# A change to a kernel

A Trainium2 kernel in Tile. Each change is traced through the code before it is run; then its result is given, and at the end why.

## The inputs

From the reference program:

~~~python
kernel_name = 'mk_conv_preact_d4_conv_nchw32_c1f305'
~~~

The reference program's inputs, by name, type and shape:

~~~text
x: float32 [8, 32, 256, 256]
L0_conv_w1r: float32 [32, 32, 32, 32]
L0_conv_w1i: float32 [32, 32, 32, 32]
L0_conv_w2r: float32 [32, 32, 32, 32]
L0_conv_w2i: float32 [32, 32, 32, 32]
L0_conv_bias: float32 [1, 32, 1, 1]
L1_conv_kernel: float32 [5, 5]
L2_conv_weight_ih: float32 [96, 96]
L2_conv_bias_ih: float32 [96]
L2_conv_weight_hh: float32 [96, 32]
L2_conv_bias_hh: float32 [96]
L3_conv_W: float32 [32, 160, 1, 1]
L3_conv_b: float32 [32]
~~~

## The kernel

This version passes the check below. Parts that the changes do not touch are left out, as marked.

~~~python
from contextlib import ExitStack
import numpy as np
import concourse.bass as bass
import concourse.tile as tile
from concourse import mybir
from concourse._compat import with_exitstack
F32 = mybir.dt.float32
AF = mybir.ActivationFunctionType
ALU = mybir.AluOpType
AX = mybir.AxisListType
PSUM = bass.MemoryType.PSUM
DRAM = bass.MemoryType.DRAM
P = 128
B, C, H, W = 8, 32, 256, 256
NG = 16
KM = 32
EPS = 1e-5
BIG = 3.0e38
AFTER = mybir.DependencyInfo(mybir.DependencyClass.Sync, mybir.DependencyReason.DATA)
A = 4
Q = H // A
NT = 9
TS = 28
ORDER = tuple(8 * i + 2 * g + c for i in range(C // 8) for c in range(2) for g in range(4))
BLOCKS = (8, 0, 1, 2, 3, 4, 5, 6, 7)
class Consts:
    pass
def load_consts(tc, pool, d):
    nc = tc.nc
    k = Consts()
    for name in ("sign", "sel", "msel", "fw", "gw", "eh", "ident", "ident32", "pair", "valid", "conv"):
        t = pool.tile(list(d[name].shape), F32, name=f"c_{name}")
        nc.sync.dma_start(out=t, in_=d[name])
        setattr(k, name, t)
    k.mean = pool.tile([P, P], F32, name="c_mean")
    nc.vector.memset(k.mean, 1.0 / (2 * H * W))
    k.dc = pool.tile([P, P], F32, name="c_dc")
    nc.vector.memset(k.dc, 0.0)
    nc.vector.memset(k.dc[0:1], 1.0 / (H * W))
    k.ones = pool.tile([P, P], F32, name="c_ones")
    nc.vector.memset(k.ones, 1.0)
    k.mhalf = pool.tile([P, NG], F32, name="c_mhalf")
    nc.vector.memset(k.mhalf, -0.5)
    return k
def finish_stats(tc, pool, psum, k, mv, n, lhsT, tag, ptag="stat", pbufs=1):
    nc = tc.nc
    sq = pool.tile([P, n], F32, name=f"sq_{tag}", tag=f"sq_{tag}")
    nc.vector.tensor_tensor(sq, mv[:, :, 0], mv[:, :, 0], ALU.mult)
    nc.vector.tensor_tensor(mv[:, :, 1], mv[:, :, 1], sq, ALU.add)
    ps = psum.tile([P, n, 2], F32, name=f"stat_{tag}", tag=ptag, bufs=pbufs)
    nc.tensor.matmul(ps, lhsT=lhsT, rhs=mv, start=True, stop=True)
    st = pool.tile([P, n, 2], F32, name=f"st_{tag}", tag=f"st_{tag}")
    nc.vector.tensor_copy(st, ps)
    sq2 = pool.tile([P, n], F32, name=f"sq2_{tag}", tag=f"sq2_{tag}")
    nc.vector.tensor_tensor(sq2, st[:, :, 0], st[:, :, 0], ALU.mult)
    ve = pool.tile([P, n], F32, name=f"ve_{tag}", tag=f"ve_{tag}")
# ... lines 57 to 60 left out
def forward_and_mix(tc, k, d, smd, xmean):
    nc = tc.nc
    CH = 4
    NK = C // CH
    HB = H // 32
    KC = 4
    AHEAD = 7
    SLICES = 4
    HW = float(H * W)
    with ExitStack() as ctx:
        one = ctx.enter_context(tc.tile_pool(name="m1", bufs=1))
        wp = ctx.enter_context(tc.tile_pool(name="mw", bufs=1))
        xf = one.tile([P, 2, B, KM, KM], F32, name="xf")
        wts = {}
        def load_weights(q, wp):
            wts[q] = wp.tile([P, KM, KC, C], F32, name=f"wt_{q}", tag="wt")
            nc.sync.dma_start(out=wts[q].rearrange("p y j o -> p (y j o)"), in_=d["wm"][q])
        with ExitStack() as inner:
            fwd = inner.enter_context(tc.tile_pool(name="a1c", bufs=1))
            xp = inner.enter_context(tc.tile_pool(name="a1x", bufs=AHEAD))
            wk = inner.enter_context(tc.tile_pool(name="a1w", bufs=2))
            sm = inner.enter_context(tc.tile_pool(name="a1s", bufs=2))
            ps = inner.enter_context(tc.tile_pool(name="a1p", bufs=1, space=PSUM))
            fh = fwd.tile([P, 2, HB, P], F32, name="fh")
            nc.sync.dma_start(out=fh, in_=d["fh"])
            junk = [fwd.tile([P, 2, 2 * H], F32, name=f"junk_{i}") for i in range(2)]
            units = [(b, n) for b in range(B) for n in range(NK)]
            zero = fwd.tile([P, B], F32, name="zero")
            xs, ys, sps, squares, turned = {}, {}, {}, {}, {}
            def load(u):
                b, n = units[u]
                xs[u] = xp.tile([P, 2, CH, H], F32, name=f"xa_{u}", tag="xa")
                nc.sync.dma_start(out=xs[u].rearrange("p t c h -> p (t c h)"), in_=d["xt"][b, n])
            def over_columns(u):
                b, n = units[u]
                if n == 0:
                    ys[b] = wk.tile([P, NK, 2, HB, KM], F32, name=f"y_{b}", tag="y")
                    squares[b] = sm.tile([P, NG], F32, name=f"sq_{b}", tag="sq")
                xt = xs.pop(u)
                yp = ps.tile([P, 2, H], F32, name=f"yp_{u}", tag="yp", bufs=3)
# ... lines 101 to 119 left out
            def over_rows(b, i, lo=0, hi=NK):
                if b not in sps:
                    sps[b] = ps.tile([P, CH, 512], F32, name=f"sp_{b}", tag="sp")
# ... lines 123 to 134 left out
            def turn(b):
                sp = sps.pop(b)
                xb = wk.tile([P, KM, KM], F32, name=f"xb_{b}", tag="xb")
                nc.vector.transpose(
                    xb.rearrange("p y x -> p (y x)"),
                    sp[:, :, 0 : NK * KM].rearrange("p i (n y) -> p y n i", y=KM),
                )
                ex = sm.tile([P, 4, NG, 2], F32, name=f"ex_{b}", tag="ex")
                nc.vector.tensor_copy(ex, squares.pop(b).unsqueeze(1).unsqueeze(3).to_broadcast([P, 4, NG, 2]))
                nc.vector.tensor_copy(zero[:, b : b + 1], xb[:, 0, 0:1])
                turned[b] = xb, ex
            def statistics(b):
                xb, ex = turned[b]
                ms = ps.tile([P, 2], F32, name=f"ms_{b}", tag="st")
# ... lines 149 to 152 left out
                st = sm.tile([P, 3], F32, name=f"st_{b}", tag="st")
# ... lines 154 to 157 left out
                rs = sm.tile([P, 1], F32, name=f"rs_{b}", tag="rs")
# ... lines 159 to 161 left out
                turned[b] = xb, rs
            def normalise(b):
                xb, rs = turned.pop(b)
                xb = xb.rearrange("p y x -> p (y x)")
                nc.vector.tensor_scalar_mul(xb, xb, rs)
                nc.scalar.activation(xf[:, 0, b].rearrange("p y x -> p (y x)"), xb, AF.Copy, scale=k.sign)
                for s in range(2):
                    for ri in range(2):
                        r, r2 = 64 * s + 32 * ri, 64 * s + 32 * (1 - ri)
                        nc.gpsimd.dma_start(
                            out=xf[r : r + 32, 1, b].rearrange("p y x -> p (y x)"), in_=xb[r2 : r2 + 32]
                        )
            with tc.manual_schedule(engines=None):
# ... lines 175 to 199 left out
                by_group = fwd.tile([P, B, NG], F32, name="by_group")
# ... lines 201 to 206 left out
                xm = ps.tile([P, B, NG], F32, name="xm", tag="st")
                nc.tensor.matmul(xm, lhsT=k.ones, rhs=by_group, start=True, stop=True)
                nc.vector.tensor_copy(xmean, xm)
        wp2 = ctx.enter_context(tc.tile_pool(name="mw2", bufs=5))
        sp = ctx.enter_context(tc.tile_pool(name="ms", bufs=2))
        ps = ctx.enter_context(tc.tile_pool(name="mp", bufs=4, space=PSUM))
        NQ = KM // KC
        KY = KM // 2
        with tc.manual_schedule(engines=None):
            for q in range(1, 6):
                load_weights(q, wp2)
            for q in range(NQ):
# ... lines 219 to 221 left out
                mps = [
                    [ps.tile([P, 2 * B, 2, KY], F32, name=f"mp_{q}_{s}_{h}", tag=f"mp{s}") for h in range(2)]
# ... lines 224 to 236 left out
                for s in range(2):
                    sm = sp.tile([P, B, 2, KM], F32, name=f"sm_{q}_{s}", tag=f"sm{s}")
# ... lines 239 to 251 left out
def inverse_and_conv(tc, k, d, smd, xmean, x2d, stb):
    nc = tc.nc
    CH = 8
    G = CH // 2
    QP = Q + 2
    HW = float(H * W)
    BANKS = ((0, 2), (2, 6), (6, 9))
    PIECES = ((0, 3), (3, 6), (6, 9))
    BEFORE = ((0,), (2,), (4,), (6,), (7,), (8,), (), ())
    BEHIND = ((1,), (3,), (5,), (), (), (), (), ())
    with ExitStack() as ctx:
        one = ctx.enter_context(tc.tile_pool(name="a2c", bufs=1))
        xp = ctx.enter_context(tc.tile_pool(name="a2x", bufs=1))
        wk = ctx.enter_context(tc.tile_pool(name="a2w", bufs=2))
        sm = ctx.enter_context(tc.tile_pool(name="a2s", bufs=3))
        ps = ctx.enter_context(tc.tile_pool(name="a2p", bufs=1, space=PSUM))
        bias = one.tile([P, C], F32, name="bias0")
        nc.sync.dma_start(out=bias, in_=d["b0"].partition_broadcast(P))
        junk = one.tile([P, 16, Q], F32, name="junk")
        x1s = []
        for i in range(5):
            t = one.tile([P, NT, CH, QP], F32, name=f"x1_{i}")
# ... lines 274 to 278 left out
        def x1_of(u, ch):
            return x1s[(2 * u + ch) % 5][0]
        def pair_of(u, ch, g, lo, hi, q0=1, rows=slice(0, P)):
            return x1s[(2 * u + ch) % 5][1][rows, 2 * lo : 2 * hi, g, q0 : q0 + Q]
        def by_pair(t):
            return t.rearrange("p (k c g) -> p k c g", c=2, g=G)
        def twice(t, n):
            return t.rearrange("p (k g) -> p k g", g=G).unsqueeze(2).to_broadcast([P, n, 2, G])
        def load_spectrum(b):
            t = xp.tile([P, C, 2, KM], F32, name=f"spec_{b}", tag="spec")
            for ri in range(2):
                for ro in range(2):
                    nc.sync.dma_start(
                        out=t[64 * ri : 64 * ri + 64, :, ro], in_=smd[b, ri ^ ro].rearrange("s x o y -> (s x) o y")
                    )
            specs[b] = t
        def spectrum(b):
            t = specs[b]
            nc.vector.tensor_scalar_mul(t[64:128, :, 1], t[64:128, :, 1], -1.0)
            y0 = ps.tile([P, C], F32, name=f"y0_{b}", tag="st")
            nc.tensor.matmul(y0, lhsT=k.dc, rhs=t[:, :, 0, 0], start=True, stop=True)
            yb = sm.tile([P, C], F32, name=f"yb_{b}", tag="yb")
            nc.vector.tensor_tensor(yb, y0, bias, ALU.add)
            pairs = by_pair(yb)
            m1 = sm.tile([P, NG], F32, name=f"m1_{b}", tag="m1")
# ... lines 304 to 307 left out
            up = sm.tile([P, C], F32, name=f"dcu_{b}", tag="dcu")
# ... lines 309 to 312 left out
        def load(u, i):
            b, h = units[u]
            lo, hi = PIECES[i]
            for ch in range(2):
                t = xp.tile([P, hi - lo, CH, Q], F32, name=f"xb_{u}_{ch}_{i}", tag=f"xb{ch}{i}")
                nc.gpsimd.dma_start(
                    out=t.rearrange("p t c q -> p (t c q)"), in_=d["xl"][b, 2 * h + ch, :, lo * CH * Q : hi * CH * Q]
                )
                for p in range(lo, hi):
                    xs[u, ch, p] = t[:, p - lo]
        def begin(u):
            state[u] = dict(
                tt=wk.tile([P, A, CH, Q], F32, name=f"tt_{u}", tag="tt"),
                sq=sm.tile([P, 2, G, 2], F32, name=f"sq1_{u}", tag="sq1"),
                s1=sm.tile([P, 2, 4, 2, G], F32, name=f"s1_{u}", tag="s1"),
                r=[None, None],
            )
        def over_rows(u, c):
            b, h = units[u]
            tp = ps.tile([P, 2, H], F32, name=f"tp_{u}_{c}", tag="s")
# ... lines 333 to 342 left out
        def over_columns(u, p):
            tt = state[u]["tt"]
            ups = [ps.tile([P, CH * Q], F32, name=f"up_{u}_{p}_{ch}", tag="up", bufs=2) for ch in range(2)]
# ... lines 346 to 362 left out
        def squares(u, ch, n):
            lo, hi = ((0, 1), (1, NT))[n]
            for g in range(G):
                nc.scalar.activation(
                    junk[:, : 2 * (hi - lo)],
                    pair_of(u, ch, g, lo, hi),
                    AF.Square,
                    accum_out=state[u]["sq"][:, ch, g, n : n + 1],
                )
        def scale(u, ch):
            sq = state[u]["sq"]
            vp = ps.tile([P, G], F32, name=f"v1_{u}_{ch}", tag="st")
            for n in range(2):
                nc.tensor.matmul(vp, lhsT=k.valid[:, n, :], rhs=sq[:, ch, :, n], start=n == 0, stop=n == 1)
            ve = sm.tile([P, G], F32, name=f"ve1_{u}_{ch}", tag=f"ve1{ch}")
            nc.vector.tensor_scalar(ve, vp, 0.0, EPS, ALU.max, ALU.add)
            r = sm.tile([P, G], F32, name=f"r1_{u}_{ch}", tag=f"r1{ch}")
            nc.gpsimd.tensor_tensor(r, ve, k.mhalf[:, :G], ALU.pow)
            state[u]["r"][ch] = r
        def conv_within(u, ch, g):
            vps = []
            for lo, hi in BANKS:
                vp = ps.tile([P, 2 * (hi - lo), Q], F32, name=f"vp_{u}_{ch}_{g}_{lo}", tag="vp", bufs=4)
                nc.tensor.matmul(vp, lhsT=k.conv[:, 0:P], rhs=pair_of(u, ch, g, lo, hi), start=True, stop=False)
                vps.append(vp)
            return vps
        def conv_across(u, ch, g, vps):
            for (lo, hi), vp in zip(BANKS, vps):
                for r, o, q0 in ((slice(0, 64), slice(64, 128), 2), (slice(64, 128), slice(0, 64), 0)):
                    nc.tensor.matmul(
                        vp[o],
                        lhsT=k.conv[r, P : P + 64],
                        rhs=pair_of(u, ch, g, lo, hi, q0, r),
                        start=False,
                        stop=True,
                    )
            s1 = state[u]["s1"]
            srcs = ((0, 1, vps[0][:, 0:2]), (1, 2, vps[0][:, 2:4]), (2, 6, vps[1]), (6, 9, vps[2]))
            for n, (lo, hi, src) in enumerate(srcs):
                x = pair_of(u, ch, g, lo, hi)
                nc.vector.scalar_tensor_tensor(
                    x, src, state[u]["r"][ch][:, g : g + 1], x, ALU.mult, ALU.add, accum_out=s1[:, 0, n, ch, g : g + 1]
                )
        def squares2(u, ch, g):
            for n, (lo, hi) in enumerate(((0, 1), (1, 2), (2, 9))):
                nc.scalar.activation(
                    junk[:, : 2 * (hi - lo)],
                    pair_of(u, ch, g, lo, hi),
                    AF.Square,
                    accum_out=state[u]["s1"][:, 1, n, ch, g : g + 1],
                )
        def store(u, ch):
            b, h = units[u]
            c0 = 2 * CH * h + CH * ch
            for a in range(A):
                for p, t in enumerate(BLOCKS):
                    lo, hi = 0 if t == 0 else 2, 32 if t == NT - 1 else 30
                    nc.sync.dma_start(
                        out=x2d[b, a, c0 : c0 + CH, TS * t + lo : TS * t + hi].rearrange("c w q -> w c q"),
                        in_=x1_of(u, ch)[32 * a + lo : 32 * a + hi, p, :, 1 : 1 + Q],
                    )
        def statistics(u):
            b, h = units[u]
            s1 = state.pop(u)["s1"]
            n8 = 2 * G
            sp = ps.tile([P, 2, n8], F32, name=f"s2_{u}", tag="st")
            for kind in range(2):
                for n in range(4 - kind):
                    nc.tensor.matmul(
                        sp[:, kind],
                        lhsT=k.valid[:, 2 + min(n, 2), :],
                        rhs=s1[:, kind, n].rearrange("p c g -> p (c g)"),
                        start=n == 0,
                        stop=n == 3 - kind,
                    )
            st = sm.tile([P, 2, n8], F32, name=f"st2_{u}", tag="st2")
            nc.vector.tensor_copy(st, sp)
            ve = sm.tile([P, n8], F32, name=f"ve2_{u}", tag="ve2")
            nc.vector.tensor_tensor(ve, st[:, 0], st[:, 0], ALU.mult)
            nc.vector.tensor_tensor(ve, st[:, 1], ve, ALU.subtract)
            nc.vector.tensor_scalar(ve, ve, 0.0, EPS, ALU.max, ALU.add)
            nc.gpsimd.tensor_tensor(st[:, 1], ve, k.mhalf[:, :n8], ALU.pow)
            for kind in range(2):
                for a in range(A):
                    nc.vector.tensor_copy(
                        by_pair(stb[:, kind, b, a, 2 * CH * h : 2 * CH * (h + 1)]), twice(st[:, kind], 2)
                    )
        def transform(u, p, again):
            over_columns(u, p)
            if p == 0:
                for ch in range(2):
                    squares(u, ch, 0)
            if again < n:
                for i, (_, hi) in enumerate(PIECES):
                    if p == hi - 1:
                        load(again, i)
        n = len(units)
        with tc.manual_schedule(engines=None):
            load_spectrum(0)
            for i in range(3):
                load(0, i)
            spectrum(0)
            for u in range(2):
# ... lines 466 to 471 left out
            for ch in range(2):
                squares(0, ch, 1)
                scale(0, ch)
            for u in range(n):
                for g in range(2 * G):
# ... lines 477 to 484 left out
                    squares2(u, g // G, g % G)
                    if g == 1 and u > 0:
                        scale(u, 1)
                    if g == 2:
                        if u > 0:
                            statistics(u - 1)
                        if u % 2 == 0 and u + 2 < n:
                            spectrum(units[u + 2][0])
                    if g == G and u + 2 < n:
                        begin(u + 2)
                    if g >= G and u + 2 < n:
                        over_rows(u + 2, 2 * (g - G))
                    if g == 5 and u + 1 < n:
                        squares(u + 1, 0, 1)
                    if g == 7 and u % 2 and u + 3 < n:
                        load_spectrum(units[u + 3][0])
                    if g % G == G - 1:
                        store(u, g // G)
                if u + 1 < n:
                    scale(u + 1, 0)
                    squares(u + 1, 1, 1)
            statistics(n - 1)
def recurrence(tc, k, d, x2d, x3d, fwd, stb, mean1, mv3):
    nc = tc.nc
    WB = 8
    NB = W // WB
    NH = 4
    NC = 2
    BC = B // NC
    with ExitStack() as ctx:
        one = ctx.enter_context(tc.tile_pool(name="bc", bufs=1))
        blk = ctx.enter_context(tc.tile_pool(name="bb", bufs=2))
        wk = ctx.enter_context(tc.tile_pool(name="bw", bufs=2))
        ps = ctx.enter_context(tc.tile_pool(name="bp", bufs=1, space=PSUM))
        def rows(i):
            return slice(32 * i, 32 * i + 32)
        wih = one.tile([P, 3, 3, C], F32, name="wih")
        whh = one.tile([P, 3, C], F32, name="whh")
        wmain = one.tile([P, 3, P], F32, name="wmain")
        nc.vector.memset(wmain, 0.0)
        for i in range(A):
            nc.sync.dma_start(out=wih[rows(i)], in_=d["wihT"].rearrange("(t c) (g o) -> c t g o", t=3, g=3))
            nc.sync.dma_start(out=whh[rows(i)], in_=d["whhT"].rearrange("c (g o) -> c g o", g=3))
            for j in range(A):
                if abs(i - j) < 2 and (i, j) not in ((1, 2), (2, 1)):
                    t = i - j + 1
                    nc.sync.dma_start(
                        out=wmain[rows(i), :, rows(j)],
                        in_=d["wihT"][32 * t : 32 * t + 32].rearrange("c (g o) -> c g o", g=3),
                    )
        bih = one.tile([P, 3], F32, name="bih")
        bhh = one.tile([P, 3], F32, name="bhh")
        nc.sync.dma_start(out=bih, in_=d["bih"])
        nc.sync.dma_start(out=bhh, in_=d["bhh"])
        brz = one.tile([P, 3], F32, name="brz")
        nc.vector.tensor_tensor(brz[:, 0:2], bih[:, 0:2], bhh[:, 0:2], ALU.add)
        nc.vector.tensor_scalar_mul(brz[:, 2:3], brz[:, 1:2], -1.0)
        scp = ps.tile([P, 3, B], F32, name="scp", tag="r0")
        for kind in range(3):
            for b in range(B):
                nc.tensor.matmul(
                    scp[:, kind, b : b + 1],
                    lhsT=stb[:, kind, b].rearrange("p a c -> p (a c)"),
                    rhs=k.ident[:, 0:1],
                    start=True,
                    stop=True,
                )
        sc = one.tile([P, 3, B], F32, name="sc2")
        nc.vector.tensor_copy(sc, scp)
        nc.vector.tensor_copy(mean1, sc[:, 2])
        shift = one.tile([P, B], F32, name="shift2")
        nc.vector.scalar_tensor_tensor(shift, sc[:, 0], -1.0, sc[:, 1], ALU.mult, ALU.mult)
        hs = [[one.tile([P, BC, Q + 2], F32, name=f"hs_{x}_{i}") for i in range(NH)] for x in range(NC)]
        for t in hs[0] + hs[1]:
            nc.vector.memset(t, 0.0)
        bst = one.tile([P, B, NB, 6], F32, name="bst")
        raws, norms, psums = {}, {}, {}
        def load(bi):
            t = blk.tile([P, B, WB, Q], F32, name=f"xw_{bi}", tag="xw", bufs=4)
            nc.sync.dma_start(
                out=t.rearrange("p b w q -> p b (w q)"),
                in_=x2d[:, :, :, bi * WB : (bi + 1) * WB, :].rearrange("b a c w q -> (a c) b (w q)"),
            )
            raws[bi] = t
            norms[bi] = blk.tile([P, B, WB, Q], F32, name=f"xn_{bi}", tag="xn")
        def normalise(bi, b):
            ins = nc.scalar.activation(
                norms[bi][:, b], raws[bi][:, b], AF.Identity, bias=shift[:, b : b + 1], scale=sc[:, 1, b : b + 1]
            )
            if bi:
                tc.keep_in_program_order(ins)
        def mm(out, i, j, lhsT, rhs, start, stop):
            return nc.tensor.matmul(out[rows(j)], lhsT=lhsT, rhs=rhs[rows(i)], start=start, stop=stop)
        R, Z, N = 0, 1, 2
        GATES = ((R, "r"), (Z, "z"), (N, "ni"))
        CROSS = ((0, 3, 0, 0), (2, 2, 1, 1), (0, 1, 2, 1), (2, 0, 3, 2))
        def own(n, gate):
            w, x = divmod(n, NC)
            if w >= W:
                return
            key = ("r", "z", "nh")[gate]
            out = psums[n, key] = ps.tile([P, BC, Q], F32, name=f"{key}_{n}", tag=f"{key}{x}")
            cur = norms[w // WB][:, x * BC : (x + 1) * BC, w % WB, :]
            for i in range(A):
                mm(out, i, i, whh[rows(i), gate, :], cur, True, gate == N)
        sem = tc.alloc_semaphore("own_parts")
        sigz = {}
        def main(n, prev):
            for gate, key in GATES:
                if gate == N:
                    psums[n, key] = ps.tile([P, BC, Q], F32, name=f"ni_{n}", tag=f"ni{n % NC}")
                nc.tensor.matmul(
                    psums[n, key], lhsT=wmain[:, gate, :], rhs=prev[:, :, 1 : 1 + Q], start=gate == N, stop=False
                )
        def cross(n, prev):
            for gate, key in GATES:
                if gate == Z:
                    own(n + 1, gate)
                for t, i, j, q0 in CROSS:
                    ins = mm(psums[n, key], i, j, wih[rows(i), t, gate, :], prev[:, :, q0 : q0 + Q], False, True)
                    if (gate, i) == (R, 3):
                        if n == NC:
                            ins._wait_ge(sem, 1)
                        else:
                            tc.add_manual_dep(ins.ins, sigz.pop(n - 1).ins.name, AFTER, reason="row groups of a bank")
                if gate != Z:
                    own(n + 1, gate)
        def step(w, x):
            bi, wi = w // WB, w % WB
            bs = slice(x * BC, (x + 1) * BC)
            raw, cur = raws[bi][:, bs, wi, :], norms[bi][:, bs, wi, :]
            new = hs[x][w % NH][:, :, 1 : 1 + Q]
            if w == 0:
                nc.vector.tensor_copy(new, cur)
            else:
                n, prev = NC * w + x, hs[x][(w - 1) % NH]
                if n == NC:
                    for gate in (R, Z, N):
                        own(n, gate)
                    tc.keep_in_program_order(nc.tensor.drain().then_inc(sem, 1))
                main(n, prev)
                cross(n, prev)
                p = {g: psums.pop((NC * w + x, g)) for g in ("r", "z", "ni", "nh")}
                r = wk.tile([P, BC, Q], F32, name=f"rs_{w}_{x}", tag=f"rs{x}")
                z = wk.tile([P, BC, Q], F32, name=f"zs_{w}_{x}", tag=f"zs{x}")
                m = wk.tile([P, BC, Q], F32, name=f"n_{w}_{x}", tag=f"n{x}")
                zm = wk.tile([P, BC, Q], F32, name=f"zm_{w}_{x}", tag=f"zm{x}")
                a = wk.tile([P, BC, Q], F32, name=f"a_{w}_{x}", tag=f"a{x}")
                nc.scalar.activation(r, p["r"], AF.Sigmoid, bias=brz[:, 0:1])
                nc.vector.scalar_tensor_tensor(m, p["nh"], bhh[:, 2:3], r, ALU.add, ALU.mult)
                nc.vector.tensor_tensor(m, p["ni"], m, ALU.add)
                sigz[n] = nc.scalar.activation(z, p["z"], AF.Sigmoid, bias=brz[:, 1:2])
                nc.scalar.activation(zm, p["z"], AF.Sigmoid, bias=brz[:, 2:3], scale=-1.0)
                nc.scalar.activation(m, m, AF.Tanh, bias=bih[:, 2:3])
                nc.gpsimd.tensor_tensor(a, zm, cur, ALU.mult)
                late()
                nc.vector.tensor_tensor(m, m, z, ALU.mult)
                nc.vector.tensor_tensor(new, m, a, ALU.add)
            nc.gpsimd.tensor_tensor(raw, raw, new, ALU.add)
        pieces, tops = [], {}
        def late():
            if pieces:
                tc.keep_in_program_order(pieces.pop(0)())
        def store(bi, dst, t):
            for a in range(A):
                for b2 in range(2):
                    nc.sync.dma_start(
                        out=dst[bi, :, b2, a].rearrange("(i c) n -> c i n", c=C),
                        in_=t[rows(a), 4 * b2 : 4 * b2 + 4].rearrange("p i w q -> p i (w q)"),
                    )
        def running(bi, wi):
            def piece():
                if wi == 0:
                    tops[bi] = blk.tile([P, B, WB, Q], F32, name=f"fm_{bi}", tag="fm", bufs=3)
                t, x = tops[bi], raws[bi][:, :, wi]
                last = t[:, :, wi - 1] if wi else tops[bi - 1][:, :, WB - 1] if bi else x
                ins = nc.vector.tensor_tensor(t[:, :, wi], x, last, ALU.max)
                if wi == WB - 1:
                    store(bi, fwd, t)
                return ins
            pieces.append(piece)
        def finish(bi):
            raw = raws[bi]
            store(bi, x3d, raw)
            for b in range(B):
                pieces.append(
                    lambda b=b: nc.vector.bn_stats(bst[:, b, bi, :], raw[:, b].rearrange("p w q -> p (w q)"))
                )
        load(0)
        for b in range(B):
            normalise(0, b)
        for bi in range(NB):
            if bi + 1 < NB:
                load(bi + 1)
            for wi in range(WB):
                for x in range(NC):
                    step(bi * WB + wi, x)
                running(bi, wi)
                if bi + 1 < NB and wi < WB // 2:
                    for b in (2 * wi, 2 * wi + 1):
                        normalise(bi + 1, b)
            finish(bi)
        while pieces:
            late()
        for b in range(B):
            nc.vector.bn_aggr(mv3[:, b, :], bst[:, b])
def maxima_and_mix(tc, k, d, x3d, fwd, mv3, mean1, out):
    nc = tc.nc
    WB = 8
    NB = W // WB
    with ExitStack() as ctx:
        one = ctx.enter_context(tc.tile_pool(name="cc", bufs=1))
        blk = ctx.enter_context(tc.tile_pool(name="cb", bufs=2))
        op = ctx.enter_context(tc.tile_pool(name="co", bufs=3))
        ps = ctx.enter_context(tc.tile_pool(name="cp", bufs=2, space=PSUM))
        w3 = one.tile([P, 5, C], F32, name="w3")
        b3 = one.tile([P, 1], F32, name="b3")
        for j in range(4):
            q = slice(32 * j, 32 * j + 32)
            nc.sync.dma_start(out=w3[q], in_=d["w3T"].rearrange("(t c) o -> c t o", t=5))
            nc.sync.dma_start(out=b3[q], in_=d["b3"].unsqueeze(1))
        sta, _ = finish_stats(tc, one, ps, k, mv3, B, k.pair, "c", "o1", 2)
        st = one.tile([P, 2, 2], F32, name="st3")
        for i in range(4):
            q = slice(32 * i, 32 * i + 32)
            nc.vector.tensor_copy(st[q], sta[q, i::4, :])
        shift = one.tile([P, 2], F32, name="shift3")
        nc.vector.scalar_tensor_tensor(shift, st[:, :, 0], -1.0, st[:, :, 1], ALU.mult, ALU.mult)
        wsc = one.tile([P, 2, 5, C], F32, name="wsc")
        for b2 in range(2):
            nc.vector.tensor_scalar_mul(wsc[:, b2], w3, st[:, b2, 1:2])
            nc.vector.tensor_tensor(wsc[:, b2, 0], wsc[:, b2, 0], k.ident32, ALU.add)
        wsum = one.tile([P, A, C], F32, name="wsum")
        nc.vector.tensor_tensor(wsum[:, 0], w3[:, 0], w3[:, 1], ALU.add)
        for t in range(2, 5):
            nc.vector.tensor_tensor(wsum[:, 0], wsum[:, 0], w3[:, t], ALU.add)
        for j in range(1, A):
            nc.vector.tensor_copy(wsum[:, j], wsum[:, 0])
        sel = one.tile([P, 2, 4], F32, name="sel")
        nc.vector.memset(sel, 0.0)
        for i in range(4):
            q = slice(32 * i, 32 * i + 32)
            nc.vector.tensor_copy(sel[q, :, i], shift[q])
        bp = ps.tile([P, 2, 4], F32, name="bp", tag="o0")
        nc.tensor.matmul(
            bp.rearrange("p b i -> p (b i)"),
            lhsT=wsum.rearrange("p j o -> p (j o)"),
            rhs=sel.rearrange("p b i -> p (b i)"),
            start=True,
            stop=True,
        )
        bres = one.tile([P, 2, 4], F32, name="bres")
        nc.vector.tensor_scalar_add(bres, bp, b3[:, 0:1])
        nc.vector.tensor_tensor(bres, bres, mean1.rearrange("p (b i) -> p b i", b=2), ALU.add)
        QP = Q + 2
        cuts = one.tile([P, 2, 2 * WB, QP], F32, name="cuts")
# ... lines 741 to 744 left out
        top = one.tile([P, 2, WB, QP], F32, name="top")
        nc.vector.memset(top, -BIG)
        xs = {}
        def load(bi):
            for src, tag, bufs in ((x3d, "x3", 2), (fwd, "fw", 2)):
                t = xs[bi, tag] = blk.tile([P, 2, A, WB, Q], F32, name=f"{tag}_{bi}", tag=tag, bufs=bufs)
                nc.sync.dma_start(out=t.rearrange("p b a w q -> p b a (w q)"), in_=src[bi])
        after = None
        with tc.manual_schedule(engines=None):
            load(NB - 1)
            for bi in range(NB - 1, -1, -1):
                if bi > 0:
                    load(bi - 1)
                xt, fw = xs.pop((bi, "x3")), xs.pop((bi, "fw"))
                rev = blk.tile([P, 2, A, WB, Q], F32, name=f"rv_{bi}", tag="rv")
                if after is not None:
                    nc.vector.tensor_tensor(rev[:, :, :, WB - 1, :], after, xt[:, :, :, WB - 1, :], ALU.max)
                else:
                    nc.vector.tensor_copy(rev[:, :, :, WB - 1, :], xt[:, :, :, WB - 1, :])
                for w in range(WB - 2, -1, -1):
                    nc.vector.tensor_tensor(rev[:, :, :, w, :], rev[:, :, :, w + 1, :], xt[:, :, :, w, :], ALU.max)
                after = rev[:, :, :, 0, :]
                x = [xt[:, :, a] for a in range(A)]
                down = blk.tile([P, 3, 2, WB, Q], F32, name=f"dn_{bi}", tag="dn", bufs=1)
                up = blk.tile([P, 3, 2, WB, Q], F32, name=f"up_{bi}", tag="up", bufs=1)
                dq = blk.tile([P, 2, WB, QP], F32, name=f"dq_{bi}", tag="dq", bufs=1)
                uq = blk.tile([P, 2, WB, QP], F32, name=f"uq_{bi}", tag="uq", bufs=1)
                tt = nc.vector.tensor_tensor
                tt(down[:, 1], x[0], x[1], ALU.max)
                tt(up[:, 1], x[2], x[3], ALU.max)
                tt(top[:, :, :, 1 : 1 + Q], down[:, 1], up[:, 1], ALU.max)
                df, uf, tf = (t.rearrange("p b w q -> p (b w q)") for t in (dq, uq, top))
                nc.vector.tensor_tensor_scan(df, cutf[:, 0], tf, -BIG, ALU.min, ALU.max)
                nc.vector.tensor_tensor_scan(uf[:, ::-1], cutf[:, 1, ::-1], tf[:, ::-1], -BIG, ALU.min, ALU.max)
                before, after4 = dq[:, :, :, 0:Q], uq[:, :, :, 2 : 2 + Q]
                tt(down[:, 0], before, x[0], ALU.max)
                tt(down[:, 1], before, down[:, 1], ALU.max)
                tt(down[:, 2], down[:, 1], x[2], ALU.max)
                tt(up[:, 2], after4, x[3], ALU.max)
                tt(up[:, 1], after4, up[:, 1], ALU.max)
                tt(up[:, 0], up[:, 1], x[1], ALU.max)
                downs = [down[:, 0], down[:, 1], down[:, 2], dq[:, :, :, 1 : 1 + Q]]
                ups = [uq[:, :, :, 1 : 1 + Q], up[:, 0], up[:, 1], up[:, 2]]
                fws, rvs = [fw[:, :, a] for a in range(A)], [rev[:, :, a] for a in range(A)]
                pts = [
                    [ps.tile([P, 2 * H], F32, name=f"o_{bi}_{b2}_{i}", tag=f"o{i}") for i in range(4)] for b2 in range(2)
                ]
                def mix(b2, t, src, first=False, last=False):
                    for j in range(A):
                        for i in range(4):
                            q = slice(32 * i, 32 * i + 32)
                            nc.tensor.matmul(
                                pts[b2][i][32 * j : 32 * j + 32].rearrange("p (w q) -> p w q", q=Q),
                                lhsT=wsc[q, b2, t, :],
                                rhs=src[j][q, b2],
                                start=first,
                                stop=last,
                            )
                for t, src in ((0, x), (3, fws), (4, rvs)):
                    for b2 in range(2):
                        mix(b2, t, src, first=t == 0)
                for b2 in range(2):
                    mix(b2, 1, downs)
                    mix(b2, 2, ups, last=True)
                    ot = op.tile([P, 4, 2 * H], F32, name=f"ot_{bi}_{b2}", tag="ot")
                    for i in range(4):
                        nc.scalar.activation(ot[:, i], pts[b2][i], AF.Identity, bias=bres[:, b2, i : i + 1])
                    nc.scalar.dma_start(out=out[bi, b2], in_=ot)
@with_exitstack
def kernel_body(ctx: ExitStack, tc: tile.TileContext, d: dict, out: bass.AP):
    pool = ctx.enter_context(tc.tile_pool(name="const", bufs=1))
    dram = ctx.enter_context(tc.tile_pool(name="scratch", bufs=1, space=DRAM))
    k = load_consts(tc, pool, d)
    xmean = pool.tile([P, B, NG], F32, name="xmean")
    mean1 = pool.tile([P, B], F32, name="mean1")
    mv3 = pool.tile([P, B, 2], F32, name="mv3")
    smd = dram.tile([B, 2, 2, KM, C, KM], F32, name="smd")
    x2d = dram.tile([B, A, C, W, Q], F32, name="x2d")
    x3d = dram.tile([W // 8, P, 2, A, 8 * Q], F32, name="x3d")
    fwd = dram.tile([W // 8, P, 2, A, 8 * Q], F32, name="fwd")
    forward_and_mix(tc, k, d, smd, xmean)
    with tc.tile_pool(name="later", bufs=1) as later:
        stb = later.tile([P, 3, B, A, C], F32, name="stb")
# ... lines 828 to 830 left out
def constants():
# ... lines 832 to 834 left out
    def angle(f, t):
        return 2.0 * np.pi * (np.outer(f, t) % 256) / 256.0
    a = angle(n, ky)
    fw = np.stack([np.cos(a), -np.sin(a)], 1).reshape(2, P, 2, KM).transpose(1, 0, 2, 3)
# ... lines 839 to 842 left out
    fh = np.tile(fh.reshape(8, 32, 2, P).transpose(1, 2, 0, 3), (4, 1, 1, 1))
    sign = np.where(np.arange(P) % 64 < 32, 1.0, -1.0)[:, None]
    i = np.arange(P)
    sel = (i[:, None] < C) * (i[:, None] // 2 == np.arange(NG)) / (2.0 * H * W)
# ... lines 847 to 854 left out
    ident32 = np.tile(np.eye(C), (4, 1))
# ... lines 856 to 860 left out
    both = {"fh": fh, "fw": fw, "sign": sign, "sel": sel, "msel": msel, "gw": gw, "eh": eh, "ident": ident, "ident32": ident32, "pair": pair, "valid": valid}
# ... lines 862 to 875 left out
def arrays_of(inputs):
    a = {name: np.asarray(v) for name, v in inputs.items()}
    wc = TS * np.array(BLOCKS)[:, None] + np.arange(32)[None, :]
    order = np.array(ORDER)
# ... lines 880 to 885 left out
    laid = {
# ... lines 887 to 892 left out
        "bih": np.tile(a["L2_conv_bias_ih"][order3].reshape(3, C).T, (4, 1)),
        "whhT": a["L2_conv_weight_hh"][order3][:, order].T,
        "bhh": np.tile(a["L2_conv_bias_hh"][order3].reshape(3, C).T, (4, 1)),
# ... lines 896 to 899 left out
def kernel(**inputs):
# ... lines 901 to 904 left out
    for name, a in arrays_of(inputs).items():
        arrays[f"in_{name}_dram"] = a
        d[name] = nc.dram_tensor(
            f"in_{name}_dram", a.shape, mybir.dt.from_np(a.dtype), kind="ExternalInput"
        ).ap()
    out = nc.dram_tensor("out_0_dram", (W // 8, 2, P, 4, 2 * H), F32, kind="ExternalOutput").ap()
# ... lines 911 to 916 left out
~~~

## The check

Each version is built for the chip and then run in the instruction-level simulator with its race detector on. The run must end, and the outputs must be finite and agree with the reference within bounds. A version can fail by a data race, a semaphore race, a deadlock, NaN or inf, wrong values, a read of memory that it has not written, or a refusal by the build. The simulator fills memory that was never written with NaN and refuses most reads of bytes that still belong to an earlier tile. Tile gives a tile its slot at its first write; tiles of one tag take their slots in the order in which the code first writes them, while other ready work may be reordered; a deadlock over slots is found when the kernel is built.

## Change 1, to the kernel above

~~~diff
--- before.py
+++ after.py
@@ -518,20 +518,21 @@
         ps = ctx.enter_context(tc.tile_pool(name="bp", bufs=1, space=PSUM))
         def rows(i):
             return slice(32 * i, 32 * i + 32)
-        wih = one.tile([P, 3, 3, C], F32, name="wih")
-        whh = one.tile([P, 3, C], F32, name="whh")
-        wmain = one.tile([P, 3, P], F32, name="wmain")
-        nc.vector.memset(wmain, 0.0)
+        weights = one.tile([P, 4, 3, 2 * C], F32, name="weights")
+        nc.vector.memset(weights, 0.0)
+        def put(kind, i, j, src):
+            at = slice(32 * (j % 2), 32 * (j % 2) + 32)
+            nc.sync.dma_start(out=weights[rows(i), kind, :, at], in_=src.rearrange("c (g o) -> c g o", g=3))
+        def tap(t):
+            return d["wihT"][32 * t : 32 * t + 32]
         for i in range(A):
-            nc.sync.dma_start(out=wih[rows(i)], in_=d["wihT"].rearrange("(t c) (g o) -> c t g o", t=3, g=3))
-            nc.sync.dma_start(out=whh[rows(i)], in_=d["whhT"].rearrange("c (g o) -> c g o", g=3))
-            for j in range(A):
-                if abs(i - j) < 2 and (i, j) not in ((1, 2), (2, 1)):
-                    t = i - j + 1
-                    nc.sync.dma_start(
-                        out=wmain[rows(i), :, rows(j)],
-                        in_=d["wihT"][32 * t : 32 * t + 32].rearrange("c (g o) -> c g o", g=3),
-                    )
+            put(0, i, i, tap(1))
+            put(0, i, i ^ 1, tap(0 if i % 2 else 2))
+            put(1, i, i, d["whhT"])
+        put(2, 1, 2, tap(0))
+        put(2, 2, 1, tap(2))
+        put(3, 3, 0, tap(0))
+        put(3, 0, 3, tap(2))
         bih = one.tile([P, 3], F32, name="bih")
         bhh = one.tile([P, 3], F32, name="bhh")
         nc.sync.dma_start(out=bih, in_=d["bih"])
@@ -567,48 +568,63 @@
             )
             raws[bi] = t
             norms[bi] = blk.tile([P, B, WB, Q], F32, name=f"xn_{bi}", tag="xn")
-        def normalise(bi, b):
-            ins = nc.scalar.activation(
-                norms[bi][:, b], raws[bi][:, b], AF.Identity, bias=shift[:, b : b + 1], scale=sc[:, 1, b : b + 1]
+        def normalise(bi, b, half):
+            w = slice(half * WB // 2, (half + 1) * WB // 2)
+            nc.scalar.activation(
+                norms[bi][:, b, w], raws[bi][:, b, w], AF.Identity, bias=shift[:, b : b + 1], scale=sc[:, 1, b : b + 1]
             )
-            if bi:
-                tc.keep_in_program_order(ins)
-        def mm(out, i, j, lhsT, rhs, start, stop):
-            return nc.tensor.matmul(out[rows(j)], lhsT=lhsT, rhs=rhs[rows(i)], start=start, stop=stop)
         R, Z, N = 0, 1, 2
-        GATES = ((R, "r"), (Z, "z"), (N, "ni"))
-        CROSS = ((0, 3, 0, 0), (2, 2, 1, 1), (0, 1, 2, 1), (2, 0, 3, 2))
+        OWN, WITHIN, SAME, NEXT = 1, 0, 2, 3
+        pairs = (slice(0, 64), slice(64, 128))
+        done = {}
+        def order(ins, key, after):
+            if key:
+                done.setdefault(key, []).append(ins)
+            for other in done.pop(after, ()):
+                tc.add_manual_dep(ins.ins, other.ins.name, AFTER, reason="row groups of a bank")
+        def within(out, kind, gate, src, start, stop, key=None, after=None):
+            for i, r in enumerate(pairs):
+                ins = nc.tensor.matmul(out[r], lhsT=weights[r, kind, gate, :], rhs=src[r], start=start, stop=stop)
+                order(ins, key, after)
+        def across(out, kind, gate, prev, stop, key=None, after=None):
+            for i, q0 in ((0, 2), (1, 0)):
+                r = pairs[i]
+                q0 = q0 if kind == NEXT else 1
+                ins = nc.tensor.matmul(
+                    out[pairs[1 - i]],
+                    lhsT=weights[r, kind, gate, :],
+                    rhs=prev[r, :, q0 : q0 + Q],
+                    start=False,
+                    stop=stop,
+                )
+                order(ins, key, after)
         def own(n, gate):
             w, x = divmod(n, NC)
             if w >= W:
                 return
             key = ("r", "z", "nh")[gate]
-            out = psums[n, key] = ps.tile([P, BC, Q], F32, name=f"{key}_{n}", tag=f"{key}{x}")
-            cur = norms[w // WB][:, x * BC : (x + 1) * BC, w % WB, :]
-            for i in range(A):
-                mm(out, i, i, whh[rows(i), gate, :], cur, True, gate == N)
-        sem = tc.alloc_semaphore("own_parts")
-        sigz = {}
-        def main(n, prev):
-            for gate, key in GATES:
-                if gate == N:
-                    psums[n, key] = ps.tile([P, BC, Q], F32, name=f"ni_{n}", tag=f"ni{n % NC}")
-                nc.tensor.matmul(
-                    psums[n, key], lhsT=wmain[:, gate, :], rhs=prev[:, :, 1 : 1 + Q], start=gate == N, stop=False
-                )
-        def cross(n, prev):
-            for gate, key in GATES:
-                if gate == Z:
-                    own(n + 1, gate)
-                for t, i, j, q0 in CROSS:
-                    ins = mm(psums[n, key], i, j, wih[rows(i), t, gate, :], prev[:, :, q0 : q0 + Q], False, True)
-                    if (gate, i) == (R, 3):
-                        if n == NC:
-                            ins._wait_ge(sem, 1)
-                        else:
-                            tc.add_manual_dep(ins.ins, sigz.pop(n - 1).ins.name, AFTER, reason="row groups of a bank")
-                if gate != Z:
-                    own(n + 1, gate)
+            if gate == N:
+                t = psums[n, key] = ps.tile([P, 2, BC, Q], F32, name=f"nh_{n}", tag=f"nh{x}")
+                out = t[:, 0]
+            else:
+                out = psums[n, key] = ps.tile([P, BC, Q], F32, name=f"{key}_{n}", tag=f"{key}{x}")
+            within(out, OWN, gate, norms[w // WB][:, x * BC : (x + 1) * BC, w % WB, :], True, gate == N, "own z" if gate == Z else None)
+        def gates(n, prev):
+            same = prev[:, :, 1 : 1 + Q]
+            r, z = psums[n, "r"], psums[n, "z"]
+            ni = psums[n, "ni"] = ps.tile([P, BC, Q], F32, name=f"ni_{n}", tag=f"ni{n % NC}")
+            within(r, WITHIN, R, same, False, False, "within r")
+            across(z, SAME, Z, prev, False, after="own z")
+            within(ni, WITHIN, N, same, True, False, "within n")
+            across(z, NEXT, Z, prev, False, "across z")
+            own(n + 1, Z)
+            across(r, SAME, R, prev, False, after="within r")
+            within(z, WITHIN, Z, same, False, True, after="across z")
+            across(r, NEXT, R, prev, True)
+            own(n + 1, R)
+            across(ni, SAME, N, prev, False, after="within n")
+            own(n + 1, N)
+            across(ni, NEXT, N, prev, True)
         def step(w, x):
             bi, wi = w // WB, w % WB
             bs = slice(x * BC, (x + 1) * BC)
@@ -619,32 +635,29 @@
             else:
                 n, prev = NC * w + x, hs[x][(w - 1) % NH]
                 if n == NC:
-                    for gate in (R, Z, N):
+                    for gate in (Z, R, N):
                         own(n, gate)
-                    tc.keep_in_program_order(nc.tensor.drain().then_inc(sem, 1))
-                main(n, prev)
-                cross(n, prev)
-                p = {g: psums.pop((NC * w + x, g)) for g in ("r", "z", "ni", "nh")}
+                gates(n, prev)
+                p = {g: psums.pop((n, g)) for g in ("r", "z", "ni", "nh")}
                 r = wk.tile([P, BC, Q], F32, name=f"rs_{w}_{x}", tag=f"rs{x}")
-                z = wk.tile([P, BC, Q], F32, name=f"zs_{w}_{x}", tag=f"zs{x}")
                 m = wk.tile([P, BC, Q], F32, name=f"n_{w}_{x}", tag=f"n{x}")
                 zm = wk.tile([P, BC, Q], F32, name=f"zm_{w}_{x}", tag=f"zm{x}")
                 a = wk.tile([P, BC, Q], F32, name=f"a_{w}_{x}", tag=f"a{x}")
+                nh, z = p["nh"][:, 0], p["nh"][:, 1]
                 nc.scalar.activation(r, p["r"], AF.Sigmoid, bias=brz[:, 0:1])
-                nc.vector.scalar_tensor_tensor(m, p["nh"], bhh[:, 2:3], r, ALU.add, ALU.mult)
+                nhr = nc.vector.scalar_tensor_tensor(m, nh, bhh[:, 2:3], r, ALU.add, ALU.mult)
+                nc.scalar.activation(zm, p["z"], AF.Sigmoid, bias=brz[:, 2:3], scale=-1.0)
+                ins = nc.scalar.activation(z, p["z"], AF.Sigmoid, bias=brz[:, 1:2])
+                tc.add_manual_dep(ins.ins, nhr.ins.name, AFTER, reason="one engine in a bank at a time")
                 nc.vector.tensor_tensor(m, p["ni"], m, ALU.add)
-                sigz[n] = nc.scalar.activation(z, p["z"], AF.Sigmoid, bias=brz[:, 1:2])
-                nc.scalar.activation(zm, p["z"], AF.Sigmoid, bias=brz[:, 2:3], scale=-1.0)
                 nc.scalar.activation(m, m, AF.Tanh, bias=bih[:, 2:3])
                 nc.gpsimd.tensor_tensor(a, zm, cur, ALU.mult)
-                late()
-                nc.vector.tensor_tensor(m, m, z, ALU.mult)
-                nc.vector.tensor_tensor(new, m, a, ALU.add)
+                if pieces[x]:
+                    pieces[x].pop(0)()
+                nc.vector.tensor_tensor(z, m, z, ALU.mult)
+                nc.vector.tensor_tensor(new, z, a, ALU.add)
             nc.gpsimd.tensor_tensor(raw, raw, new, ALU.add)
-        pieces, tops = [], {}
-        def late():
-            if pieces:
-                tc.keep_in_program_order(pieces.pop(0)())
+        pieces, tops = ([], []), {}
         def store(bi, dst, t):
             for a in range(A):
                 for b2 in range(2):
@@ -658,34 +671,36 @@
                     tops[bi] = blk.tile([P, B, WB, Q], F32, name=f"fm_{bi}", tag="fm", bufs=3)
                 t, x = tops[bi], raws[bi][:, :, wi]
                 last = t[:, :, wi - 1] if wi else tops[bi - 1][:, :, WB - 1] if bi else x
-                ins = nc.vector.tensor_tensor(t[:, :, wi], x, last, ALU.max)
+                nc.vector.tensor_tensor(t[:, :, wi], x, last, ALU.max)
                 if wi == WB - 1:
                     store(bi, fwd, t)
-                return ins
-            pieces.append(piece)
+            pieces[0].append(piece)
         def finish(bi):
             raw = raws[bi]
             store(bi, x3d, raw)
             for b in range(B):
-                pieces.append(
+                pieces[1].append(
                     lambda b=b: nc.vector.bn_stats(bst[:, b, bi, :], raw[:, b].rearrange("p w q -> p (w q)"))
                 )
-        load(0)
-        for b in range(B):
-            normalise(0, b)
-        for bi in range(NB):
-            if bi + 1 < NB:
-                load(bi + 1)
-            for wi in range(WB):
-                for x in range(NC):
-                    step(bi * WB + wi, x)
-                running(bi, wi)
-                if bi + 1 < NB and wi < WB // 2:
-                    for b in (2 * wi, 2 * wi + 1):
-                        normalise(bi + 1, b)
-            finish(bi)
-        while pieces:
-            late()
+        with tc.manual_schedule(engines=None):
+            load(0)
+            load(1)
+            for half in range(2):
+                for b in range(B):
+                    normalise(0, b, half)
+            for bi in range(NB):
+                for wi in range(WB):
+                    if wi == WB // 2 and bi + 2 < NB:
+                        load(bi + 2)
+                    for x in range(NC):
+                        step(bi * WB + wi, x)
+                        if bi + 1 < NB:
+                            half, b = divmod(NC * wi + x, B)
+                            normalise(bi + 1, b, half)
+                    running(bi, wi)
+                finish(bi)
+            for piece in pieces[0] + pieces[1]:
+                piece()
         for b in range(B):
             nc.vector.bn_aggr(mv3[:, b, :], bst[:, b])
 def maxima_and_mix(tc, k, d, x3d, fwd, mv3, mean1, out):
~~~

### Trace

1. The hunks, in diff order.
   - Weights: `wih`, `whh` and `wmain` become one SBUF tile `weights` [128, 4, 3, 64], filled by `put`. Kind 0 is within a pair of row blocks, 1 is the own part (`whhT`), 2 and 3 are across pairs.
   - `normalise` takes a half and loses `keep_in_program_order`.
   - `mm`, `main`, `cross`, the semaphore `own_parts`, the drain and `sigz` go. `order`, `within`, `across`, `gates` and a new `own` come. The PSUM tile `nh` becomes [P, 2, 4, 64].
   - `step`: `zs` in SBUF goes and `z` lives in `nh[:, 1]`. One manual dependency runs from `nhr` to the `z` sigmoid.
   - `pieces` is split into two lists, and `late` goes.
   - The main loop enters `manual_schedule`, with `load` two blocks ahead.

2. Space. `weights` takes 4·3·64·4 = 3072 bytes per partition; the removed tiles took 1152 + 384 + 1536 = 3072. The `zs` buffers are freed. In PSUM, `nh` is 2·4·64·4 = 2048 bytes, exactly one bank. Tags r, z, nh, ni times two give 8 banks, with `scp` sharing `r0`. The space fits.

3. Operand legality. `weights[r, kind, gate, :]` is [64, 64], `src[r]` covers 64 partitions and 256 columns, and `out[r]` starts at partition 0 or 64. `tensor_tensor(z, m, z)` has one PSUM input and an fp32 PSUM output. The add into `new` also has one PSUM input. The Trainium skill's PSUM page allows one PSUM tensor input for VectorE and 4-byte writes. The GpSimd operands `zm`, `cur` and `a` are in SBUF. All are legal.

4. Are there unwritten weight bytes? `memset(weights, 0.0)` covers the tile, and the `put` DMAs overwrite parts of it; Tile orders these by overlap. Each source [32, 96] becomes [32, 3, 32] and the destination slice is [32, 3, 32]. No NaN comes from here.

5. Which taps go where? The old rule was `t = i - j + 1` for `wmain[rows(i), :, rows(j)]`, and `CROSS` agrees, modulo 4 where blocks 3 and 0 meet: (t=0, i=1, j=2), (t=2, i=2, j=1), (t=0, i=3, j=0), (t=2, i=0, j=3).
   - Kind 1, `put(1, i, i, d["whhT"])`: diagonal, as before.
   - Kind 2: `put(2, 1, 2, tap(0))` sits on rows 32–63, columns 0–31. Pair 0 writes `out[64:128]`, so column block 0 is j = 2. Tap 0 matches. `put(2, 2, 1, tap(2))` sits on rows 64–95, columns 32–63, which is j = 1. Tap 2 matches.
   - Kind 3: (3, 0, tap 0) and (0, 3, tap 2) match. The shifts are `q0` = 0 for pair 1 and 2 for pair 0, as in `CROSS`.
   - Kind 0 diagonal: tap 1 matches 0 + 1.
   - Kind 0 off diagonal: `put(0, i, i ^ 1, tap(0 if i % 2 else 2))`. For i = 0, j = 1, the old rule gives t = 0 − 1 + 1 = 0; the new line gives tap 2. For i = 1, j = 0, the old gives 2 and the new gives 0. For i = 2, j = 3: old 0, new 2. For i = 3, j = 2: old 2, new 0.

6. Could the swap be undone elsewhere? `put` places `src` at `rows(i)` and column block `j % 2`. So i = 0, j = 1 lands on rows 0–31, columns 32–63, and `within` writes `out[r]` from the same pair r: contraction block 0, output block 1. No transposition of i and j occurs. The source `tap(t)` is `d["wihT"][32 * t : 32 * t + 32]`, the same slice that the old code read. The diff leaves `arrays_of` unchanged, so the layout of `wihT` stays as it was. The direction is also internally inconsistent: 1→2 uses tap 0, while 0→1, equally one row downward, uses tap 2. The swap stands: four of the ten neighbouring-block terms of the three-tap convolution use the opposite edge tap. The values stay finite because every gate is a sigmoid or tanh.

7. How large is the effect? `gates` calls `within` with WITHIN for R, Z and N at every n from 2 to 511. Every output row takes one wrong neighbour weight, and the error feeds the recurrence over 255 columns. It then goes through `raw + new`, the stores to `x3d` and `fwd`, and the final mix. The three taps are separate slices of the weight input; nothing printed makes taps 0 and 2 equal.

8. Does a PSUM collision come first? Different row tiles meet in a bank × quadrant between `within` (pair 0 to 0–63) and `across` (pair 1 to 0–63).
   - z: own parts, keyed "own z", then the first `across` carries dependencies on both. After `across(z, NEXT, ..., "across z")`, the closing `within` waits for both.
   - r: `within` follows own parts of the same row tiles, and `across` waits on "within r".
   - ni: `across` waits on "within n".
   - For n = 2 the own parts are appended before `gates(2)` pops them. Then `own(3, Z)` refills the key after the pop, and n = 3 pops it. For n = 511, `own(512)` returns early.
   
   The second matmul of each later call carries no wait, but MATMULs start in program order behind the first. How the builder realises a Sync edge between two PE instructions is not printed, so a race there remains only possible.

9. The shared `nh` bank. `nhr` reads half 0 on VectorE, and the ACT write of half 1 has the manual edge from it. VectorE's multiply reads ACT's `z`. The next PE write into that tag, `own(n + 2, N)` inside `gates(n + 1)`, waits for the old tile's release, and its accessors are all issued by the end of step n. No collision appears.

10. Accumulation. Each `start=True` pair clears its own quadrants. r, z and ni each close with a pair with `stop` true, covering all 128 partitions. `nh` opens and closes in one pair. ACT data in half 1 is unaffected because only bits are cleared.

11. Normalisation. Block bi issues `normalise(bi + 1, b, half)` at index 2·wi + x: half 0 in wi 0–3, half 1 in wi 4–7. `own(n + 1)` at wi = 7, x = 1 reads w = 0 of the next block, written by index 7 at the latest. Block 0 is done up front. Reads follow writes.

12. Slots under the manual order. `load(bi + 2)` at wi = 4 needs the xw slot of bi − 2. Its eight `bn_stats` are popped on x = 1 in block bi − 1, and its last running maximum at that block's first x = 0 step. `norms[bi + 2]` is first written in block bi + 1 after step (0, x=0), when the reads of `norms[bi]` are already issued. For bi = 31 the leftovers run after the loop. No slot cycle is found.

13. Weighing. The swapped taps are certain on every schedule, and finite. The only competing risk is the realisation of same-engine edges, which is merely possible. The forecast is a run that ends with outputs differing from the reference, caused by `tap(0 if i % 2 else 2)`.

Verdict before the run: it gives wrong values (chance of passing: 4 in 100).

### Result

The version failed with a data race.

~~~text
PsumBankConflict: PSUM bank conflict (core 0): PE WRITE(z_2_10674) and the earlier PE WRITE(z_2_10674) both use PSUM bank 1, partitions 64-95, and nothing orders them: the earlier instruction is PE instruction #5411 and engine PE is only synchronized with PE instructions through #5409. PSUM collision: two Tensor Engine matmuls from different row tiles (stationary operands at SBUF partitions 64 and 0, tiling mode 64x64) write the same PSUM bank quadrant (partitions 64-127 and 64-127) without ordering. The PE array runs different row tiles of one tiling mode concurrently; on trn2 this is NRT error 1004 (PSUM_COLLISION) at 4 or more fp32 columns per matmul and silently wrong sums at 1-2 columns.
Prior Instruction I-10676 :  PE Matmult wait:S[DMAHW2_49]>=2608 out=[dt.float32@z_2_10674_set+16384:[[256, 64], [1, 256]]] in=[dt.float32@xn_0_10648_set+262208:[[4096, 64], [512, 4], [1, 64]], dt.float32@weights_10572_set+49408:[[768, 64], [1, 64]]] start_tensor_calc=True stop_tensor_calc=False tile_size=(64, 64) tile_position=(64, 64) 
Current Instruction I-10686 :  PE Matmult wait:S[DMAHW3_49]>=2608 out=[dt.float32@z_2_10674_set+16384:[[256, 64], [1, 256]]] in=[dt.float32@hs_0_0_10627_set+1:[[264, 64], [66, 4], [1, 64]], dt.float32@weights_10572_set+448:[[768, 64], [1, 64]]] start_tensor_calc=False stop_tensor_calc=False tile_size=(64, 64) tile_position=(0, 64) 
~~~

## Trying a fix

The message names two writes of `z_2` on partitions 64-127. The earlier is `own(2, Z)`'s second matmul, stationary rows at 64. The later is the first of `across(z, SAME, Z, ...)`, rows at 0; its offset 448 is 2·192 + 64. `order` does pop "own z" and adds an edge to both own matmuls, yet PE is synchronised only through #5409, before #5411, so the PE-to-PE `add_manual_dep` supplied no completion wait. The change set this off by replacing the drain, the semaphore and the ACT edge. The edges for r, ni and the closing z part share the fault. A repair needs real completion waits: a drain that increments a semaphore before `across(z, SAME, ...)` covers own z and within r; another before `within(z, ...)` covers across z and within n. Step 5's swapped taps are also real, and are mended.

~~~diff
--- before.py
+++ after.py
@@ -528,5 +528,5 @@
         for i in range(A):
             put(0, i, i, tap(1))
-            put(0, i, i ^ 1, tap(0 if i % 2 else 2))
+            put(0, i, i ^ 1, tap(2 if i % 2 else 0))
             put(1, i, i, d["whhT"])
         put(2, 1, 2, tap(0))
@@ -577,15 +577,18 @@
         OWN, WITHIN, SAME, NEXT = 1, 0, 2, 3
         pairs = (slice(0, 64), slice(64, 128))
-        done = {}
-        def order(ins, key, after):
-            if key:
-                done.setdefault(key, []).append(ins)
-            for other in done.pop(after, ()):
-                tc.add_manual_dep(ins.ins, other.ins.name, AFTER, reason="row groups of a bank")
-        def within(out, kind, gate, src, start, stop, key=None, after=None):
+        sem = tc.alloc_semaphore("row_groups")
+        drains = []
+        def drain():
+            drains.append(nc.tensor.drain().then_inc(sem, 1))
+        def within(out, kind, gate, src, start, stop, fence=False):
+            if fence:
+                drain()
             for i, r in enumerate(pairs):
                 ins = nc.tensor.matmul(out[r], lhsT=weights[r, kind, gate, :], rhs=src[r], start=start, stop=stop)
-                order(ins, key, after)
-        def across(out, kind, gate, prev, stop, key=None, after=None):
+                if fence and i == 0:
+                    ins._wait_ge(sem, len(drains))
+        def across(out, kind, gate, prev, stop, fence=False):
+            if fence:
+                drain()
             for i, q0 in ((0, 2), (1, 0)):
                 r = pairs[i]
@@ -598,5 +601,6 @@
                     stop=stop,
                 )
-                order(ins, key, after)
+                if fence and i == 0:
+                    ins._wait_ge(sem, len(drains))
         def own(n, gate):
             w, x = divmod(n, NC)
@@ -609,19 +613,19 @@
             else:
                 out = psums[n, key] = ps.tile([P, BC, Q], F32, name=f"{key}_{n}", tag=f"{key}{x}")
-            within(out, OWN, gate, norms[w // WB][:, x * BC : (x + 1) * BC, w % WB, :], True, gate == N, "own z" if gate == Z else None)
+            within(out, OWN, gate, norms[w // WB][:, x * BC : (x + 1) * BC, w % WB, :], True, gate == N)
         def gates(n, prev):
             same = prev[:, :, 1 : 1 + Q]
             r, z = psums[n, "r"], psums[n, "z"]
             ni = psums[n, "ni"] = ps.tile([P, BC, Q], F32, name=f"ni_{n}", tag=f"ni{n % NC}")
-            within(r, WITHIN, R, same, False, False, "within r")
-            across(z, SAME, Z, prev, False, after="own z")
-            within(ni, WITHIN, N, same, True, False, "within n")
-            across(z, NEXT, Z, prev, False, "across z")
+            within(r, WITHIN, R, same, False, False)
+            across(z, SAME, Z, prev, False, fence=True)
+            within(ni, WITHIN, N, same, True, False)
+            across(z, NEXT, Z, prev, False)
             own(n + 1, Z)
-            across(r, SAME, R, prev, False, after="within r")
-            within(z, WITHIN, Z, same, False, True, after="across z")
+            across(r, SAME, R, prev, False)
+            within(z, WITHIN, Z, same, False, True, fence=True)
             across(r, NEXT, R, prev, True)
             own(n + 1, R)
-            across(ni, SAME, N, prev, False, after="within n")
+            across(ni, SAME, N, prev, False)
             own(n + 1, N)
             across(ni, NEXT, N, prev, True)
~~~

Every change of row tile in a z, r or ni bank now follows a drain whose increment the next matmul waits for, the means the passing kernel used at n = 2. Each step adds two increments, 510 steps give 1020, and every later increment follows the earlier wait on PE. The taps match the old rule again. The main risk is that the manual schedule places a drain differently or refuses a wait on a matmul that has a DMA wait too. Chance of passing: 77 in 100.

The patched version passed the check.

The run confirms that real completion waits end the race; the patched version was not run on a chip. It cures the fault but adds more order than needed: each drain empties TensorE, also of r and `nh` matmuls, and gives up that overlap. "Every change of row tile" is too wide: `within`'s two matmuls change it undrained, in separate quadrants. The tap hunk was needed by the code, but no run tested it alone.

## Why change 1 failed

The deciding rule, in the Trainium skill's PSUM page and in the message, is that matmuls from different row tiles of one tiling mode must not write one bank quadrant at once. Before the change a drain with a semaphore kept them apart in the first step, and afterwards a wait on a ScalarE sigmoid, another engine's instruction. A chip is exposed too, though six matmuls are coded between this pair and whether the two overlap was not run.

The trace in hindsight. Step 8 visited the place and credited the edges: "z: own parts, keyed "own z", then the first `across` carries dependencies on both". Its statements that the closing `within` "waits for both" and that `across` "waits on" the `within` parts of r and ni are false in the same way. It relied on a Sync edge between two PE instructions yielding a wait, admitted that the realisation is not printed, and called the race only possible; step 13 then ranked it second.

The replaced code showed the warning. It used a drain, `then_inc` and `ins._wait_ge(sem, 1)` for the first step, and afterwards an edge from `sigz`, a ScalarE instruction, so no PE-to-PE edge carried this order. Step 8's remark that the second matmul of a call starts behind the first helps only where the first really waits: the patched version also waits only at `i == 0`, but here the first `across` had no such wait, and starting in order alone does not separate row tiles, which run concurrently.

Steps 5 and 7 hold on the printed code. Step 6 counts ten neighbouring-block terms where the `put` calls make eight: taps 0 and 2 were swapped in four of them, and the patched version writes `tap(2 if i % 2 else 0)`. The failing run stopped before that fault could be shown.

To carry over. When a change replaces a drain, semaphore wait or cross-engine edge that keeps TensorE row tiles apart in a PSUM bank quadrant, check that the new order between PE instructions is an actual completion wait: a recorded same-engine edge gave none here.
